# A change to a kernel

A Trainium2 kernel in raw Bass. Each change is traced through the code before it is run; then its result is given, and at the end why.

## The inputs

From the reference program:

~~~python
kernel_name = 'mk_conv_preact_d2_conv_nchw768_32eb48'
~~~

The reference program's inputs, by name, type and shape:

~~~text
x: float32 [2, 768, 64, 64]
L0_conv_in_proj_w: float32 [1536, 768]
L0_conv_conv_w: float32 [1536, 1, 3, 3]
L0_conv_conv_b: float32 [1536]
L0_conv_x_proj_w: float32 [56, 1536]
L0_conv_dt_w: float32 [1, 1536, 48]
L0_conv_dt_b: float32 [1, 1536]
L0_conv_A_log: float32 [1, 1536, 4]
L0_conv_D_param: float32 [1, 1536]
L0_conv_ln_g: float32 [1536]
L0_conv_ln_b: float32 [1536]
L0_conv_out_proj_w: float32 [768, 1536]
L1_conv_W_qkv: float32 [768, 768]
L1_conv_W_out: float32 [768, 768]
L1_conv_temp: float32 [12, 1]
~~~

## The kernel

This version passes the check below. Parts that the changes do not touch are left out, as marked.

~~~python
from contextlib import ExitStack
import concourse.bass as bass
from concourse import mybir
from concourse.alu_op_type import AluOpType as ALU
F32 = mybir.dt.float32
F32R = mybir.dt.float32r
ACT = mybir.ActivationFunctionType
AX = mybir.AxisListType
P = 128
EXPSET = "natural_log_exp_and_others"
SPSET = "softplus"
def wait(eng, sem, value):
    if value > 0:
        eng.wait_ge(sem, value)
# ... lines 15 to 32 left out
def group_norm_scale(vec, pe, act, nc, s, stats, nstat, tmp, psum, quad, eps, scale, bias):
    own, dev, mean_g, var_g = tmp[:, 0:2], tmp[:, 2:3], tmp[:, 3:4], tmp[:, 4:5]
    lg, half = tmp[:, 5:6], tmp[:, 6:7]
    v, p, a = s
    def vector_steps(v0, p0, a0):
        if stats is None:
            nc.vector.tensor_copy(dev, own[:, 0:1]).then_inc(v, 1)
        else:
            nc.vector.bn_aggr(own, stats.rearrange("p n s -> p (n s)")).then_inc(v, 1)
        vec.wait_ge(p, p0 + 1)
        nc.vector.tensor_copy(mean_g, psum[:, 0:1]).then_inc(v, 1)
        vec.wait_ge(v, v0 + 2)
        nc.vector.tensor_sub(dev, own[:, 0:1], mean_g).then_inc(v, 1)
        vec.wait_ge(v, v0 + 3)
        nc.vector.tensor_mul(dev, dev, dev).then_inc(v, 1)
        vec.wait_ge(v, v0 + 4)
        nc.vector.tensor_add(dev, dev, own[:, 1:2]).then_inc(v, 1)
        vec.wait_ge(p, p0 + 2)
        nc.vector.tensor_scalar(var_g, psum[:, 1:2], eps, None, ALU.add).then_inc(v, 1)
        vec.wait_ge(a, a0 + 2)
        nc.vector.tensor_mul(lg, half, half).then_inc(v, 1)
        vec.wait_ge(v, v0 + 7)
        nc.vector.tensor_mul(lg, lg, var_g).then_inc(v, 1)
        vec.wait_ge(v, v0 + 8)
        nc.vector.tensor_scalar(lg, lg, -0.5, 1.5, ALU.mult, ALU.add).then_inc(v, 1)
        vec.wait_ge(v, v0 + 9)
        nc.vector.tensor_mul(scale, lg, half).then_inc(v, 1)
        vec.wait_ge(v, v0 + 10)
        nc.vector.tensor_scalar(bias, mean_g, scale, -1.0, ALU.mult, ALU.mult).then_inc(v, 1)
    def tensor_steps(v0, p0, a0):
        pe.wait_ge(v, v0 + 1)
        nc.tensor.matmul(psum[:, 0:1], quad, own[:, 0:1], start=True, stop=True).then_inc(p, 1)
        pe.wait_ge(v, v0 + 5)
        nc.tensor.matmul(psum[:, 1:2], quad, dev, start=True, stop=True).then_inc(p, 1)
    def scalar_steps(v0, p0, a0):
        act.wait_ge(v, v0 + 6)
        nc.scalar.activation(lg, var_g, ACT.Ln).then_inc(a, 1)
        act.wait_ge(a, a0 + 1)
        nc.scalar.activation(half, lg, ACT.Exp, scale=-0.5).then_inc(a, 1)
    return vector_steps, tensor_steps, scalar_steps
GN_V, GN_P, GN_A = 11, 2, 2
def build(nc, x, win, wout, xpw, dtw, cw, cols, alog, wqkv, wo2, temp, quad_d, pick_d, sel_d, selb_d,
          ident_d, out):
    B, C, H, W = x.shape
    T = H * W
    ROWS = 8
    N = ROWS * W
    CPB = H // ROWS
    NCH = B * CPB
    XT = C // P
    K = win.shape[0]
    NT = NCH * K
    R = dtw.shape[0]
    NS = 4
    PW = W + 2
    XTR = x.rearrange("b (p t) h w -> b p t (h w)", t=XT)
    OUTR = out.rearrange("b (p t) h w -> b p t (h w)", t=XT)
    x1_d = nc.dram_tensor("x1_scratch", [B, P, XT, T], F32).ap()
    woc_d = nc.dram_tensor("wout_scratch", [XT, P, K, P], F32).ap()
    bc_d = nc.dram_tensor("bc_scratch", [NCH, 2 * NS, N], F32).ap()
    q_d = nc.dram_tensor("q_scratch", [B, XT, CPB, P, N], F32).ap()
    with ExitStack() as keep:
        def sbk(name, shape):
            return keep.enter_context(nc.sbuf_tensor(name, shape, F32))
        quad = sbk("quad", [P, P])
        gsc = sbk("gsc", [P, 2 * B])
        gbi = sbk("gbi", [P, 2 * B])
        stats1 = sbk("stats1", [P, CPB * XT, 6])
        sum1 = sbk("sum1", [P, B, CPB * XT])
        sq1 = sbk("sq1", [P, B, CPB * XT])
        gtmp = sbk("gtmp", [P, 12])
# ... lines 104 to 110 left out
def layer0(nc, g):
    (B, C, T, N, ROWS, W, CPB, NCH, XT, K, NT, R, NS, PW) = (
        g[n] for n in "B C T N ROWS W CPB NCH XT K NT R NS PW".split())
    XTR, x1_d, woc_d, bc_d = g["XTR"], g["x1_d"], g["woc_d"], g["bc_d"]
    quad, gsc, gbi, stats1, gtmp = g["quad"], g["gsc"], g["gbi"], g["stats1"], g["gtmp"]
    sum1, sq1 = g["sum1"], g["sq1"]
    DI = K * P
    with ExitStack() as ctx:
        def sb(name, shape):
            return ctx.enter_context(nc.sbuf_tensor(name, shape, F32))
        cwt = sb("conv_w", [P, K, 9])
        colt = sb("cols", [P, 5, K])
        At = sb("A", [P, K * NS])
        xpt = sb("xproj_w", [P, K, 64])
        dtt = sb("dt_w", [64 + R, DI // 2])
        bm = sb("b_m", [P, XT])
        pick = sb("pick", [P, 2])
        ident0 = sb("ident0", [P, P])
        rst = sb("token_rstd", [P, N // P])
        tst = sb("token_stats", [P, 4, N // P])
# ... lines 131 to 241 stand in the diff
        WV = sb("win_v", [P, NW * XT * P + NV * (ROWS + 2) * PW])
        WR = WV[:, 0:NW * XT * P].rearrange("p (s t q) -> p s t q", s=NW, t=XT)
        OR = sb("wout_ring", [P, NO, HALF, P])
# ... lines 245 to 252 stand in the diff
        DL = sb("delta", [P, ND, N])
        DU = sb("du", [P, N])
        SQ = sb("sq", [P, 2, N])
        LS = sb("ln_sums", [P, N])
        CT = sb("conv_part", [P, 2, N])
        RS = sb("ln_rstd", [P, N])
        XD = sb("x_dbl", [P, N])
        JK = ctx.enter_context(nc.sbuf_tensor("sq_out", [P, N], mybir.dt.bfloat16))
        ST = sb("state", [P, K, NS])
        def ps(name, shape):
            return ctx.enter_context(nc.psum_tensor(name, shape, F32))
        p_in, p_cv, p_ln, p_op = (ps("p_" + n, [P, N]) for n in "in cv ln op".split())
        p_dt, p_da = ps("p_dt", [P, 2, N]), ps("p_da", [P, 2, N])
        p_sq, p_y = (p_ln[0:32, :], p_ln[32:64, :]), (p_ln[64:96, :], p_ln[96:P, :])
        def sem(name):
            return ctx.enter_context(nc.semaphore(name))
        s_win = [sem(f"s_win{n}") for n in range(NW)]
        s_wor = [sem(f"s_wor{n}") for n in range(NO)]
        s_xin, s_bw, s_b, s_c = sem("s_xin"), sem("s_bw"), sem("s_b"), [sem("s_c0"), sem("s_c1")]
        s_gv, s_gp, s_ga, s_st = sem("s_gv1"), sem("s_gp1"), sem("s_ga1"), sem("s_st1")
        s_xs = [sem(f"s_xst{n}") for n in range(4)]
        s_xrl = [sem(f"s_xrl{n}") for n in range(NX)]
        s_xrs = [sem(f"s_xrs{n}") for n in range(NX)]
# ... lines 276 to 284 stand in the diff
        NSP = 4
        S_XP, S_LN, S_OP = (12, 13, 14), 31, 31
        S_OV = S_OP + 2
        CL = NCH - 1
# ... lines 289 to 294 stand in the diff
            i = S - lag
            return i if 0 <= i < NT else None
# ... lines 297 to 307 left out
        def half_at(S):
            c, e = divmod(S - S_OP, K)
# ... lines 310 to 312 left out
            return r if not odd and 0 <= r < XT * CL else None
        NPIECE = CPB * XT
# ... lines 315 to 327 stand in the diff
            k = c % CPB
            lo = 0 if c == 0 else (ROWS * k + 1) * W
            hi = T if k == CPB - 1 else (ROWS * (k + 1) + 1) * W
            return lo, hi
        def joint(c):
            return c % CPB == CPB - 1 and c < CL
        def joints(c):
            return max(c, 0) // CPB if not joint(c) else c // CPB + 1
# ... lines 336 to 351 left out
        def rows(ap):
            return ap.rearrange("p (r w) -> p r w", w=W)
        def load_x(eng, c):
            lo, hi = cols_of(c)
            wait(eng, s_inp, K * c)
            eng.dma_start(XN[:, :, 0:hi - lo], XTR[c // CPB, :, :, lo:hi]).then_inc(s_xin, 16)
            if joint(c):
                eng.dma_start(XN[:, :, N - W:N], XTR[c // CPB + 1, :, :, 0:W]).then_inc(s_xin, 16)
        with nc.Block() as block:
            @block.sync
            def _(sp):
                def load_win(i):
                    if i < NT:
                        wait(sp, s_inp, i - NW + 1)
                        sp.dma_start(WR[:, i % NW], g["win"][i % K]).then_inc(s_win[i % NW], 16)
                def load_wout(e):
                    if e < 2 * XT * CL + 4:
                        wait(sp, s_op, e - NO + 1)
                        m, h = divmod(e % (2 * XT), 2)
                        if e >= 2 * XT * CL:
# ... lines 372 to 388 stand in the diff
                    r = out_at(S, S_OV - 1)
                    if r is not None:
                        c, m = divmod(r, XT)
                        b, k = divmod(c, CPB)
                        if r >= NX:
                            sp.wait_ge(s_xrs[r % NX], 16 * (r // NX))
                            sp.wait_ge(s_bn, r - NX + 1)
                        sp.dma_start(XR[:, r % NX, :], XTR[b, :, m, k * N:(k + 1) * N])\
                          .then_inc(s_xrl[r % NX], 16)
                    r = out_at(S, S_OV + 2)
                    if r is not None:
                        c, m = divmod(r, XT)
                        b, k = divmod(c, CPB)
# ... lines 402 to 408 stand in the diff
                        sp.wait_ge(s_xd, c + 1)
                        sp.dma_start(bc_d[c], XD[R:R + 2 * NS, :]).then_inc(s_bw, 16)
                        sp.wait_ge(s_bw, 16 * (c + 1))
                        wait(sp, s_dbu, K * c)
                        sp.dma_start(BB[:].rearrange("p n t -> p (n t)"),
                                     bc_d[c, 0:NS].rearrange("n t -> (n t)").partition_broadcast(P))\
# ... lines 415 to 422 left out
                    if S == NT + 2:
# ... lines 424 to 426 left out
                        for m in range(4):
                            dst = WOA[:, m] if m < 2 else WOB[:, m - 2]
                            sp.dma_start(dst, woc_d[m]).then_inc(s_wol, 16)
                    if S == S_PAIR:
                        sp.wait_ge(s_op, 2 * XT * (CL - 1))
                        for m in range(XT):
                            sp.dma_start(last_x(m), XTR[B - 1, :, m, T - N:T]).then_inc(s_xll, 16)
                for e in range(SLOTS - S_OP + 1, 2 * XT * CL + 4):
                    load_wout(e)
                for r in range(XT * CL, XT * NCH):
                    sp.wait_ge(s_ov, r + 1)
# ... lines 438 to 444 stand in the diff
                    pe.wait_ge(s_xd, i // K + 1)
                    wait(pe, s_delta, i)
                    wait(pe, s_rstd, norms_before(S))
                    for h in range(2):
                        jj = (i % K) // 2
                        nc.tensor.matmul(p_dt[:, h, :], dtt[64 * h:64 * h + R, jj * P:(jj + 1) * P],
# ... lines 451 to 481 stand in the diff
                    pe.wait_ge(s_xe, c + 1)
                    nc.tensor.matmul(p_dt[:, 1, :], fold[:], XD[:], start=True, stop=True).then_inc(s_xf, 1)
                def out_proj(c, m, ks):
# ... lines 485 to 487 left out
                    if ks[0] == 0:
                        wait(pe, s_ov, r)
                    pe.wait_ge(s_wor[e % NO], 16 * (e // NO + 1))
                    for k in ks:
                        last = nc.tensor.matmul(p_op[:], OR[:, e % NO, k - h * HALF, :], ucol(c * K + k),
                                                start=(k == 0), stop=(k == K - 1))
                    if ks[-1] % HALF == HALF - 1:
# ... lines 495 to 501 stand in the diff
                            pe.wait_ge(s_tap, len(TAPS) * NT)
                        else:
                            pe.wait_ge(s_delta, NT)
                            pe.wait_ge(s_rstd, CL)
                    pe.wait_ge(s_y, K * CL + ks[-1] + 1)
                    for k in ks:
                        for m in ms:
                            w = WOA[:, m] if m < 2 else WOB[:, m - 2]
                            last = nc.tensor.matmul(last_bank(m), w[:, k, :], ucol(K * CL + k),
                                                    start=(k == 0), stop=(k == K - 1))
                            if k == K - 1:
                                last.then_inc(s_opl, 1)
                def last_out_proj(m):
                    for h in range(2):
                        e = 2 * XT * CL + 2 * (m - 4) + h
                        pe.wait_ge(s_wor[e % NO], 16 * (e // NO + 1))
                        for k in range(h * HALF, (h + 1) * HALF):
# ... lines 519 to 533 stand in the diff
                    within = new is not None and new >= K
                    inside = new is not None and to_fold is not None
# ... lines 536 to 589 left out
                    for q in range(3):
# ... lines 591 to 596 left out
                        for k in range(4 * q, 4 * q + 4):
                            h = k % 2
                            last = nc.tensor.matmul(p_dt[64 * h:64 * h + 64, 0, :], xpt[:, k, :], ucol(c * K + k),
# ... lines 600 to 608 left out
                pe.wait_ge(s_ov, XT * CL)
                last_out_proj(4)
                last_out_proj(5)
# ... lines 612 to 624 stand in the diff
                        nc.scalar.activation(o, o, ACT.Identity, bias=gbi[:, b + 1:b + 2], scale=gsc[:, b + 1:b + 2])\
                          .then_inc(s_xn, 1)
                def decay(i, n):
                    j = i % K
                    act.wait_ge(s_delta, i + 1)
                    wait(act, s_cm, NS * i + n - 1)
                    nc.scalar.activation(p_da[:, n % 2, :], DL[:, i % ND, :], ACT.Exp,
                                         scale=At[:, j * NS + n:j * NS + n + 1]).then_inc(s_da, 1)
                def keep_state(i, p):
                    act.wait_ge(s_cm, NS * i + 2 * p + 2)
                    nc.scalar.activation(ST[:, i % K, 2 * p:2 * p + 2], p_da[:, :, N - 1], ACT.Copy).then_inc(s_scp, 1)
                def product(i, n):
                    wait(act, s_conv, 2 * (i - 1) + n + 1)
                    nc.scalar.activation(rows(CT[:, n]), win_view(i, 2, 1 + n), ACT.Copy,
                                         scale=cwt[:, i % K, 7 + n:8 + n]).then_inc(s_ct, 1)
                def row_out(i):
# ... lines 641 to 647 stand in the diff
                        act.wait_ge(s_du, i - ND + 1)
                        act.wait_ge(s_da, NS * (i - ND + 1))
                    nc.scalar.activation(DL[:, i % ND, :], p_dt[:, i % 2, :], ACT.Softplus,
                                         bias=dtb[:, i % K:i % K + 1]).then_inc(s_delta, 1)
                def evacuate(i):
                    c, j = divmod(i, K)
                    k = c % CPB
                    wait(act, s_tap, len(TAPS) * (i - NV + 1))
                    wait(act, s_ct, 2 * (i - NV + 1))
                    if c > 0 and k == 0:
                        act.wait_ge(s_hout, houts(i - K))
                        nc.scalar.activation(VS[:, i % NV, 1, 1:1 + W], HA[:, j, 1], ACT.Copy).then_inc(s_hin, 1)
                    if k > 0:
                        act.wait_ge(s_hout, houts(i - K))
                        nc.scalar.activation(VS[:, i % NV, 0:2, 1:1 + W], HA[:, j], ACT.Copy)\
# ... lines 663 to 705 stand in the diff
                        norm1_shift()
                    if S == S_NORM1 + 4:
                        norm1_scale()
                    c = chunk_at(S, S_LN + 2)
                    if c is not None:
                        act.wait_ge(s_rsb, c + 1)
                        wait(act, s_oa, XT * c)
                        nc.scalar.activation(RS[:], norm_bank(c)[:, 1, :], ACT.Copy).then_inc(s_rstd, 1)
# ... lines 714 to 751 left out
                    if c is not None:
                        act.wait_ge(s_xf, c + 1)
                        nc.scalar.activation(XD[:], p_dt[:, 1, :], ACT.Copy).then_inc(s_xd, 1)
                    if S % K == 0 and S < NT:
                        load_norm(S // K)
                    c = chunk_at(S, S_LN + 1)
# ... lines 758 to 764 stand in the diff
                        nc.scalar.preload_act_table_set(SPSET)
                        softplus(pairs[0])
                        softplus(pairs[0] + 1)
                        nc.scalar.preload_act_table_set(EXPSET)
# ... lines 769 to 819 left out
                for r in range(XT * CL, XT * NCH):
                    act.wait_ge(s_ov, r + 1)
                    wait(act, s_bn, r)
                    n = (r % XT) * CPB + CPB - 1
                    nc.scalar.activation(JK[:], last_x(r % XT), ACT.Square, bias=gbi[:, B - 1:B],
# ... lines 825 to 832 stand in the diff
                        gi = G[:, y % NG]
                        pool.wait_ge(s_cm, NS * (y + 1))
                        nc.gpsimd.dma_start(gi[:, 0:2], gi[:, 2:4], accum_op=ALU.add).then_inc(s_ns1[y % NG], 16)
                    b = tile(S, L_CONV + 1)
                    if b is not None:
                        pool.wait_ge(s_ct, 2 * b + 1)
                        pool.wait_ge(s_tap, len(TAPS) * (b + 1))
                        nc.gpsimd.tensor_tensor(ucol(b), ucol(b), CT[:, 0], ALU.add).then_inc(s_conv, 1)
                        pool.wait_ge(s_ct, 2 * b + 2)
                        pool.wait_ge(s_conv, 2 * b + 1)
                        nc.gpsimd.tensor_tensor(ucol(b), ucol(b), CT[:, 1], ALU.add).then_inc(s_conv, 1)
                    if i is not None:
                        pool.wait_ge(s_delta, i + 1)
                        wait(pool, s_dbu, i)
                        nc.gpsimd.tensor_tensor(DU[:], DL[:, i % ND, :], ucol(i), ALU.mult).then_inc(s_du, 1)
                    if i is not None:
                        c = i // K
                        pool.wait_ge(s_du, i + 1)
                        wait(pool, s_y, i - NG + 1)
                        pool.wait_ge(s_b, 16 * (c + 1))
                        nc.gpsimd.tensor_tensor(G[:, i % NG], DU[:].unsqueeze(1).broadcast_to([P, NS, N]),
                                                BB[:], ALU.mult).then_inc(s_dbu, 1)
                    if y is not None:
                        pool.wait_ge(s_ns1[y % NG], 16 * (y // NG + 1))
                        nc.gpsimd.tensor_tensor(gi[:, 0], gi[:, 0], gi[:, 1], ALU.add).then_inc(s_ns2, 1)
                    if y is not None:
                        pool.wait_ge(s_ns2, y + 1)
                        pool.wait_ge(s_skip, y + 1)
                        nc.gpsimd.tensor_tensor(ucol(y), ucol(y), gi[:, 0], ALU.add).then_inc(s_y, 1)
                    i = tile(S, 0)
                    if i is not None:
                        k, j = (i // K) % CPB, i % K
                        if j < NV and k in (0, CPB - 1):
                            wait(pool, s_tap, len(TAPS) * (i - NV + 1))
                            wait(pool, s_ct, 2 * (i - NV + 1))
                            nc.gpsimd.memset(VS[:, i % NV, 0 if k == 0 else ROWS + 1, :], 0.0).then_inc(s_zero, 1)
            @block.vector
            def _(vec):
# ... lines 871 to 881 left out
                def times_c(i, n):
                    vec.wait_ge(s_scan, NS * i + n + 1)
                    vec.wait_ge(s_c[n // 2], 16 * (i // K + 1))
                    nc.vector.tensor_tensor(G[:, i % NG, n], p_da[:, n % 2, :], CB[:, n], ALU.mult).then_inc(s_cm, 1)
                def tap(i, q):
# ... lines 887 to 891 left out
                        vec.wait_ge(s_tap, len(TAPS) * i + q)
# ... lines 893 to 898 stand in the diff
                    nc.vector.scalar_tensor_tensor(rows(dst), win_view(i, dy, dx),
                                                   cwt[:, j, 3 * dy + dx:3 * dy + dx + 1],
                                                   rows(p_cv[:]), ALU.mult, ALU.add).then_inc(s_tap, 1)
                def scale_out(r):
                    vec.wait_ge(s_op, 2 * r + 2)
                    vec.wait_ge(s_rstd, r // XT + 1)
                    nc.vector.tensor_tensor(p_op[:], p_op[:], RS[:], ALU.mult).then_inc(s_oa, 1)
                def residual_add(r):
                    m = r % XT
                    vec.wait_ge(s_oa, r + 1)
                    vec.wait_ge(s_xrl[r % NX], 16 * (r // NX + 1))
                    bb, k = divmod(r // XT, CPB)
# ... lines 911 to 924 stand in the diff
                        scan(a, 1)
# ... lines 926 to 951 left out
                    if c is not None:
# ... lines 953 to 957 left out
                        nc.vector.tensor_scalar(tst[:, 3, :], tcol(c, 5), -0.5, 1.5, ALU.mult, ALU.add)\
                          .then_inc(s_nt, 1)
                        vec.wait_ge(s_nt, 4 * c + 3)
                        nc.vector.tensor_tensor(rst[:], tcol(c, 4), tst[:, 3, :], ALU.mult).then_inc(s_nt, 1)
                    if b is not None:
                        for n in range(3, len(TAPS)):
                            tap(b, n)
# ... lines 965 to 971 stand in the diff
                    nc.vector.tensor_tensor(last_bank(m), last_bank(m), RS[:], ALU.mult).then_inc(s_oa, 1)
                def add_last(r):
# ... lines 974 to 980 stand in the diff
                    scale_last(r)
                    add_last(r)
def layer1(nc, g):
    (B, C, T, N, CPB, XT) = (g[n] for n in "B C T N CPB XT".split())
    x1_d, q_d, OUTR = g["x1_d"], g["q_d"], g["OUTR"]
    quad, gsc, gbi, gtmp = g["quad"], g["gsc"], g["gbi"], g["gtmp"]
    sum1, sq1 = g["sum1"], g["sq1"]
    NH = 12
# ... lines 989 to 992 left out
    with ExitStack() as ctx:
        def sb(name, shape, dtype=F32):
            return ctx.enter_context(nc.sbuf_tensor(name, shape, dtype))
        WX = sb("w_split", [P, XT, XT, 2, P], F32R)
# ... lines 997 to 1000 left out
        RX = sb("x1_ring", [P, NRX, N])
        LT = sb("logits_t", [P, N])
# ... lines 1003 to 1017 left out
        WR = RX[:].rearrange("p s n -> p (s n)")[:, 0:2 * C].rearrange("p (s q o) -> p s q o", s=2, q=XT)
# ... lines 1019 to 1022 left out
        def sem(name):
            return ctx.enter_context(nc.semaphore(name))
# ... lines 1025 to 1654 left out
def kernel(**inputs):
# ... lines 1656 to 1659 left out
    C, DI = 768, 1536
    XT, K = C // P, DI // P
    NH = a["l1_temp"].shape[0]
# ... lines 1663 to 1665 left out
    pick = np.zeros((P, 2, P), np.float32)
# ... lines 1667 to 1694 left out
~~~

## The check

Each version is built for the chip and then run in the instruction-level simulator with its race detector on. The run must end, and the outputs must be finite and agree with the reference within bounds. A version can fail by a data race, a semaphore race, a deadlock, NaN or inf, wrong values, a read of memory that it has not written, or a refusal by the build. The simulator fills memory that was never written with NaN and refuses most reads of bytes that still belong to an earlier tile.

## Change 1, to the kernel above

~~~diff
--- before.py
+++ after.py
@@ -131,111 +131,8 @@
         fold = sb("fold", [P, P])
         ones32 = sb("ones32", [P, 32])
         convb, dtb, Dp, lng, lnb = (colt[:, n, :] for n in range(5))
-        with ExitStack() as c0:
-            NXR = 4
-            xs = c0.enter_context(nc.sbuf_tensor("xstage", [P, NXR, T], F32))
-            stats0 = c0.enter_context(nc.sbuf_tensor("stats0", [P, CPB * XT, 6], F32))
-            wst = c0.enter_context(nc.sbuf_tensor("wstage", [P, K, C], F32))
-            wsg = c0.enter_context(nc.sbuf_tensor("wscaled", [P, K, C], F32))
-            avg = c0.enter_context(nc.sbuf_tensor("avg", [P, P], F32))
-            swap = c0.enter_context(nc.sbuf_tensor("swap", [P, P], F32))
-            pm = c0.enter_context(nc.psum_tensor("pm", [P, 2, 512], F32))
-            pb = c0.enter_context(nc.psum_tensor("pb", [P, 512], F32))
-            pg = c0.enter_context(nc.psum_tensor("pg", [P, 512], F32))
-            s_par = c0.enter_context(nc.semaphore("s_par"))
-            s_wst = c0.enter_context(nc.semaphore("s_wst"))
-            s_xs = [c0.enter_context(nc.semaphore(f"s_xs{n}")) for n in range(NXR)]
-            s_st = c0.enter_context(nc.semaphore("s_st"))
-            s_gv = c0.enter_context(nc.semaphore("s_gv"))
-            s_gp = c0.enter_context(nc.semaphore("s_gp"))
-            s_ga = c0.enter_context(nc.semaphore("s_ga"))
-            s_set = c0.enter_context(nc.semaphore("s_set"))
-            s_wsg = c0.enter_context(nc.semaphore("s_wsg"))
-            s_cm = c0.enter_context(nc.semaphore("s_colmean"))
-            s_bmp = c0.enter_context(nc.semaphore("s_bmp"))
-            s_cen = c0.enter_context(nc.semaphore("s_cen"))
-            s_wod = c0.enter_context(nc.semaphore("s_wod"))
-            s_A = c0.enter_context(nc.semaphore("s_A"))
-            H2 = C // 2
-            dtw2 = g["dtw"].rearrange("r (j two p) -> two r j p", two=2, p=P)
-            params = [(cwt[:], g["cw"]), (colt[:], g["cols"]), (At[:], g["alog"]),
-                      (dtt[0:R, :].rearrange("r (j p) -> r j p", p=P), dtw2[0]),
-                      (dtt[64:64 + R, :].rearrange("r (j p) -> r j p", p=P), dtw2[1]),
-                      (quad[:], g["quad_d"]), (fold[:], g["ident_d"]), (ident0[:], g["ident_d"]),
-                      (swap[0:64, :], g["ident_d"][64:P, :]), (swap[64:P, :], g["ident_d"][0:64, :])]
-            NB = T // 512
-            with nc.Block() as block:
-                @block.sync
-                def _(sp):
-                    for dst, src in params:
-                        sp.dma_start(dst, src).then_inc(s_par, 16)
-                    sp.wait_ge(s_set, 4)
-                    sp.dma_start(xpt[:, :, 0:R + 2 * NS], g["xpw"]).then_inc(s_par, 16)
-                    sp.dma_start(wst[:], g["wout"]).then_inc(s_wst, 16)
-                    for t in range(XT):
-                        wait(sp, s_st, NB * (t - NXR + 1))
-                        sp.dma_start(xs[:, t % NXR, :], XTR[0, :, t, :]).then_inc(s_xs[t % NXR], 16)
-                    sp.wait_ge(s_cen, 2 * K)
-                    for m in range(XT):
-                        sp.dma_start(woc_d[m], wsg[:, :, m * P:(m + 1) * P]).then_inc(s_wod, 16)
-                    sp.wait_ge(s_wod, 16 * XT)
-                norm_vector, norm_tensor, norm_scalar = group_norm_scale(
-                    nc.vector, nc.tensor, nc.scalar, nc, (s_gv, s_gp, s_ga), stats0, NB * XT, gtmp, pg, quad[:],
-                    1e-5, gsc[:, 0:1], gbi[:, 0:1])
-                @block.vector
-                def _(vec):
-                    nc.vector.memset(avg[:], 1.0 / DI).then_inc(s_set, 1)
-                    nc.vector.memset(ones32[:], 1.0).then_inc(s_set, 1)
-                    nc.vector.memset(pick[0:64, 0:1], 0.0)
-                    nc.vector.memset(pick[0:64, 1:2], 1.0 / (32 * DI))
-                    nc.vector.memset(pick[64:P, 0:1], 1.0 / (32 * DI))
-                    nc.vector.memset(pick[64:P, 1:2], 0.0).then_inc(s_set, 1)
-                    nc.vector.memset(xpt[:], 0.0).then_inc(s_set, 1)
-                    for t in range(XT):
-                        if t == XT - 2:
-                            vec.wait_ge(s_cm, 2)
-                            vec.wait_ge(s_wsg, K)
-                            for k in range(K):
-                                for h in range(2):
-                                    o = wsg[:, k, h * H2:(h + 1) * H2]
-                                    nc.vector.tensor_sub(o, o, pm[:, h, 0:H2]).then_inc(s_cen, 1)
-                        vec.wait_ge(s_xs[t % NXR], 16 * (t // NXR + 1))
-                        for q in range(NB):
-                            nc.vector.bn_stats(stats0[:, t * NB + q, :],
-                                               xs[:, t % NXR, q * 512:(q + 1) * 512]).then_inc(s_st, 1)
-                    vec.wait_ge(s_par, 16 * (len(params) + 1))
-                    nc.vector.tensor_add(fold[:], fold[:], swap[:]).then_inc(s_set, 1)
-                    vec.wait_ge(s_st, NB * XT)
-                    norm_vector(0, 0, 0)
-                    vec.wait_ge(s_bmp, 1)
-                    nc.vector.tensor_copy(bm[:], pb[:, 0:XT]).then_inc(s_set, 1)
-                @block.scalar
-                def _(act):
-                    nc.scalar.preload_act_table_set(EXPSET)
-                    act.wait_ge(s_par, 16 * (len(params) + 1))
-                    nc.scalar.activation(At[:], At[:], ACT.Exp).then_inc(s_A, 1)
-                    act.wait_ge(s_A, 1)
-                    nc.scalar.mul(At[:], At[:], -1.0).then_inc(s_A, 1)
-                    act.wait_ge(s_wst, 16)
-                    for k in range(K):
-                        nc.scalar.activation(wsg[:, k, :], wst[:, k, :], ACT.Copy,
-                                             scale=lng[:, k:k + 1]).then_inc(s_wsg, 1)
-                    norm_scalar(0, 0, 0)
-                @block.tensor
-                def _(pe):
-                    pe.wait_ge(s_set, 1)
-                    pe.wait_ge(s_wsg, K)
-                    for h in range(2):
-                        for k in range(K):
-                            last = nc.tensor.matmul(pm[:, h, 0:H2], avg[:], wsg[:, k, h * H2:(h + 1) * H2],
-                                                    start=(k == 0), stop=(k == K - 1))
-                        last.then_inc(s_cm, 1)
-                    for m in range(XT):
-                        for k in range(K):
-                            last = nc.tensor.matmul(pb[:, m:m + 1], wst[:, k, m * P:(m + 1) * P],
-                                                    lnb[:, k:k + 1], start=(k == 0), stop=(k == K - 1))
-                    last.then_inc(s_bmp, 1)
-                    norm_tensor(0, 0, 0)
+        H2 = C // 2
+        NB = T // 512
         NW, NO, NV, NX, NG, ND = 2, 2, 3, 2, 3, 5
         NU = 3 * K + 4
         HALF = K // 2
@@ -245,8 +142,8 @@
         VS = WV[:, NW * XT * P:].rearrange("p (s r w) -> p s r w", s=NV, r=ROWS + 2)
         HA = sb("halo", [P, K, 2, W])
         UY = sb("uy", [P, NU, N])
-        BB = sb("B_bc", [P, NS, N])
-        CB = sb("C_bc", [P, NS, N])
+        BC = sb("bc", [P, 2 * NS, N])
+        BB, CB = BC[:, 0:NS, :], BC[:, NS:2 * NS, :]
         XN = sb("xn", [P, XT, N + W])
         XR = sb("x_res", [P, NX, N])
         G = sb("g_ring", [P, NG, NS, N])
@@ -276,9 +173,9 @@
         (s_xn, s_inp, s_row, s_rowev, s_vev, s_hin, s_hout, s_tap0, s_tap, s_silu, s_xp, s_xd, s_dt,
          s_delta, s_du, s_dbu, s_da, s_scan, s_scp, s_cm, s_skip,
          s_ns2, s_y, s_sq, s_ln, s_ls, s_rsb, s_e2, s_var, s_vare, s_lv, s_rs0, s_nt,
-         s_rstd, s_op, s_ov, s_bn, s_pad, s_zero, s_oa, s_xe, s_xf, s_ct, s_conv) = (sem("q_" + n) for n in (
+         s_rstd, s_op, s_ov, s_bn, s_zero, s_oa, s_xe, s_xf, s_ct, s_conv) = (sem("q_" + n) for n in (
              "xn inp row rowev vev hin hout tap0 tap silu xp xd dt delta du dbu da "
-             "scan scp cm skip ns2 y sq ln ls rsb e2 var vare lv rs0 nt rstd op ov bn pad "
+             "scan scp cm skip ns2 y sq ln ls rsb e2 var vare lv rs0 nt rstd op ov bn "
              "zero oa xe xf ct conv").split())
         s_ns1 = [sem(f"q_ns1_{n}") for n in range(NG)]
         L_CONV, S_SP, L_CH, L_SCAN, L_Y, L_SQ = 2, 15, 16, 17, 18, 19
@@ -289,6 +186,23 @@
         S_PAIR = K * CL + L_SQ
         SLOTS = K * CL + S_LN + 3
         s_wol, s_opl, s_xll, s_xsl = sem("q_wol"), sem("q_opl"), sem("q_xll"), sem("q_xsl")
+        s_set = sem("q_set")
+        WT = UY[:, 18:36, :].rearrange("p c n -> p (c n)").rearrange("p (k m) -> p k m", k=K)
+        WSTORE = woc_d.rearrange("m p k q -> p k m q")
+        XRAW = G[:].rearrange("p g s n -> p (g s) n")
+        swap, lngd = XD[:, 0:P], XD[:, P:P + K]
+        dtw2 = g["dtw"].rearrange("r (j two p) -> two r j p", two=2, p=P)
+        params = [(At[:], g["alog"]), (cwt[:], g["cw"]), (quad[:], g["quad_d"]), (fold[:], g["ident_d"]), (ident0[:], g["ident_d"]),
+                  (swap[0:64, :], g["ident_d"][64:P, :]), (swap[64:P, :], g["ident_d"][0:64, :]),
+                  (dtt[0:R, :].rearrange("r (j p) -> r j p", p=P), dtw2[0]),
+                  (dtt[64:64 + R, :].rearrange("r (j p) -> r j p", p=P), dtw2[1])]
+        PAR = 16 * (len(params) + 1)
+        WIN = 32
+        WST = WIN + 16 * K
+        SET_X, SET_C, SET_L, SET_F, SET_B = 1, 6, 7, 8, 9
+        S_CEN = 3
+        BM, PM = 1, 3
+        NX0 = XT - 1
         WOA = XN[:].rearrange("p t n -> p (t n)")[:, 0:2 * K * P].rearrange("p (m k q) -> p m k q", m=2, k=K)
         WOB = WV[:, 0:2 * K * P].rearrange("p (m k q) -> p m k q", m=2, k=K)
         def tile(S, lag):
@@ -315,13 +229,24 @@
         S_NORM1 = NPIECE // 2 + 1
         def stage(n):
             return UY[:, NU - 4 + n % 4, :]
+        def stage0(t):
+            return (UY[:, 0:8, :], UY[:, 8:16, :], XRAW[:, 0:8, :], BC[:])[t % 4]
+        def xs_count(n):
+            return n // 4 + 1 + (2 if n % 4 < XT - 4 else 1)
+        def bank_in(i):
+            return p_op if i < 2 * K and i % 2 else p_in
+        def same_bank(i):
+            return i - 2 if i <= 2 * K else i - 1
+        norm0_vector, norm0_tensor, norm0_scalar = group_norm_scale(
+            nc.vector, nc.tensor, nc.scalar, nc, (s_gv, s_gp, s_ga), stats1[:], CPB * XT, gtmp, p_op, quad[:],
+            1e-5, gsc[:, 0:1], gbi[:, 0:1])
         def houts(i):
             return max(min(i + 1, NT - K), 0)
         def hins(i):
             return max(i + 1 - K, 0)
         def zeros(i):
             b, r = divmod(i, CPB * K)
-            return 2 * NV * b + min(r + 1, NV) + min(max(r + 1 - (CPB - 1) * K, 0), NV)
+            return 1 + 2 * NV * b + min(r + 1, NV) + min(max(r + 1 - (CPB - 1) * K, 0), NV)
         def first_rows(i):
             return min(i + 1, K)
         def cols_of(c):
@@ -372,17 +297,35 @@
                             m += XT - 2
                         sp.dma_start(OR[:, e % NO], woc_d[m, :, h * HALF:(h + 1) * HALF, :])\
                           .then_inc(s_wor[e % NO], 16)
+                sp.dma_start(colt[:], g["cols"]).then_inc(s_wol, 16)
+                sp.dma_start(WT, g["wout"]).then_inc(s_wol, 16)
+                sp.dma_start(stage0(0).rearrange("p c n -> p (c n)"), XTR[0, :, 0, :]).then_inc(s_xs[0], 16)
+                for dst, src in params:
+                    sp.dma_start(dst, src).then_inc(s_xll, 16)
+                sp.wait_ge(s_set, SET_X)
+                sp.dma_start(xpt[:, :, 0:R + 2 * NS], g["xpw"]).then_inc(s_xll, 16)
+                for t in range(1, XT):
+                    wait(sp, s_st, NB * (t - 3))
+                    sp.dma_start(stage0(t).rearrange("p c n -> p (c n)"), XTR[0, :, t, :]).then_inc(s_xs[t % 4], 16)
+                load_x(sp, 0)
                 for i in range(NW - 1):
                     load_win(i)
-                load_wout(0)
+                lo, hi = cols_of(1)
+                sp.dma_start(XRAW[:, 0:XT, 0:hi - lo], XTR[0, :, :, lo:hi]).then_inc(s_xsl, 16)
                 for S in range(SLOTS):
-                    if S == 0:
-                        load_x(sp, 0)
                     load_win(S + NW - 1)
+                    if 0 <= S - S_CEN - 1 < K:
+                        k = S - S_CEN - 1
+                        sp.wait_ge(s_set, SET_B + 2 * (k + 1))
+                        sp.dma_start(WSTORE[:, k], WT[:, k, :].rearrange("p (m q) -> p m q", q=P)).then_inc(s_wol, 16)
+                    if S == S_OP - 1:
+                        sp.wait_ge(s_wol, WST)
+                        load_wout(0)
                     for n in (2 * S, 2 * S + 1):
                         if n < NPIECE:
                             t, k = divmod(n, CPB)
-                            wait(sp, s_st, n - 3)
+                            if n > 3:
+                                sp.wait_ge(s_st, NPIECE + n - 3)
                             sp.dma_start(stage(n), XTR[1, :, t, k * N:(k + 1) * N]).then_inc(s_xs[n % 4], 16)
                     if S >= S_OP:
                         load_wout(S - S_OP + 1)
@@ -402,7 +345,7 @@
                         sp.wait_ge(s_ov, r + 1)
                         sp.dma_start(x1_d[b, :, m, k * N:(k + 1) * N], XR[:, r % NX, :])\
                           .then_inc(s_xrs[r % NX], 16)
-                    if S % K == K - 1 and S < NT - 1:
+                    if S % K == K - 1 and K <= S < NT - 1:
                         load_x(sp, (S + 1) // K)
                     c = chunk_at(S, S_XP[2] + 1)
                     if c is not None:
@@ -438,7 +381,7 @@
                     sp.dma_start(x1_d[B - 1, :, r % XT, T - N:T], last_x(r % XT)).then_inc(s_xsl, 16)
                 for n in range(NX):
                     sp.wait_ge(s_xrs[n], 16 * ((XT * CL - n + NX - 1) // NX))
-                sp.wait_ge(s_xsl, 16 * XT)
+                sp.wait_ge(s_xsl, 16 + 16 * XT)
             @block.tensor
             def _(pe):
                 def delta_pair(i, S):
@@ -451,31 +394,28 @@
                                          XD[64 * h:64 * h + R, :], start=True, stop=True).then_inc(s_dt, 1)
                 def first_row(i):
                     pe.wait_ge(s_win[i % NW], 16 * (i // NW + 1))
-                    pe.wait_ge(s_xn, 1)
-                    wait(pe, s_vev, i)
-                    wait(pe, s_hout, houts(i - 1))
+                    wait(pe, s_rowev, i)
                     for t in range(XT):
-                        last = nc.tensor.matmul(p_in[:, 0:W], WR[:, i % NW, t, :], XN[:, t, 0:W],
+                        if i == 0:
+                            pe.wait_ge(s_xn, t + 1)
+                        last = nc.tensor.matmul(p_ln[:, 0:W], WR[:, i % NW, t, :], XN[:, t, 0:W],
                                                 start=(t == 0), stop=(t == XT - 1))
                     last.then_inc(s_row, 1)
                 def in_proj(i, fold_of, pair_of, S):
                     c, j = divmod(i, K)
                     lo, hi = cols_of(c)
                     pe.wait_ge(s_win[i % NW], 16 * (i // NW + 1))
-                    pe.wait_ge(s_xn, c + 1 + joints(c))
-                    wait(pe, s_vev, i)
-                    wait(pe, s_hout, houts(i - 1))
-                    off = 0
-                    if c == 0:
-                        off = W
-                        pe.wait_ge(s_rowev, first_rows(i))
+                    pe.wait_ge(s_xn, NX0 + c + 1 + joints(c))
+                    wait(pe, s_vev, same_bank(i) + 1)
+                    wait(pe, s_hout, houts(same_bank(i)))
+                    off = W if c == 0 else 0
                     n = N if joint(c) else hi - lo - off
                     for t in range(XT):
                         if t == 1 and fold_of is not None:
                             fold_xproj(fold_of)
                         if t == 3 and pair_of is not None:
                             delta_pair(pair_of, S)
-                        last = nc.tensor.matmul(p_in[:, 0:n], WR[:, i % NW, t, :], XN[:, t, off:off + n],
+                        last = nc.tensor.matmul(bank_in(i)[:, 0:n], WR[:, i % NW, t, :], XN[:, t, off:off + n],
                                                 start=(t == 0), stop=(t == XT - 1))
                     last.then_inc(s_inp, 1)
                 def fold_xproj(c):
@@ -495,7 +435,7 @@
                         last.then_inc(s_op, 1)
                 def last_products(ms, ks):
                     if ks[0] == 0:
-                        pe.wait_ge(s_wol, 16 * 4)
+                        pe.wait_ge(s_wol, WST + 16 * 4)
                         if ms[0] == 0:
                             pe.wait_ge(s_vev, NT)
                             pe.wait_ge(s_hout, houts(NT - 1))
@@ -519,15 +459,30 @@
                             last = nc.tensor.matmul(last_bank(m), OR[:, e % NO, k - h * HALF, :], ucol(K * CL + k),
                                                     start=(k == 0), stop=(k == K - 1))
                         last.then_inc(s_op, 1)
+                pe.wait_ge(s_wol, WIN)
+                for m in range(XT):
+                    for k in range(K):
+                        last = nc.tensor.matmul(p_dt[:, 1, m:m + 1], WT[:, k, m * P:(m + 1) * P], lnb[:, k:k + 1],
+                                                start=(k == 0), stop=(k == K - 1))
+                last.then_inc(s_opl, 1)
+                pe.wait_ge(s_set, SET_L)
+                for h in range(2):
+                    for k in range(K):
+                        last = nc.tensor.matmul(p_da[:, h, 0:H2], lngd[:, k:k + 1].broadcast_to([P, P]),
+                                                WT[:, k, h * H2:(h + 1) * H2], start=(k == 0), stop=(k == K - 1))
+                    last.then_inc(s_opl, 1)
+                pe.wait_ge(s_xll, PAR)
+                norm0_tensor(0, 0, 0)
+                pe.wait_ge(s_set, SET_F)
                 for S in range(SLOTS):
                     if S == S_NORM1 + 1:
-                        pe.wait_ge(s_gv, 1)
+                        pe.wait_ge(s_gv, GN_V + 1)
                         nc.tensor.matmul(p_op[:, 0:1], quad[:], gtmp[:, 0:1], start=True, stop=True).then_inc(s_gp, 1)
                     if S == S_NORM1 + 3:
-                        pe.wait_ge(s_ga, 4)
+                        pe.wait_ge(s_ga, GN_A + 4)
                         nc.tensor.matmul(p_op[:, 1:2], quad[:], gtmp[:, 2:3], start=True, stop=True).then_inc(s_gp, 1)
                     if S == S_OP:
-                        pe.wait_ge(s_ga, 13)
+                        pe.wait_ge(s_ga, GN_A + 13)
                     pairs = pairs_at(S)
                     new = tile(S, 0)
                     to_fold = chunk_at(S, S_XP[2] + 1)
@@ -612,13 +567,31 @@
             @block.scalar
             def _(act):
                 nc.scalar.preload_act_table_set(EXPSET)
-                act.wait_ge(s_pad, 1)
+                act.wait_ge(s_zero, 1)
+                act.wait_ge(s_wol, WIN)
+                act.wait_ge(s_xll, PAR)
+                nc.scalar.activation(At[:], At[:], ACT.Exp).then_inc(s_lv, 1)
+                act.wait_ge(s_lv, 1)
+                nc.scalar.mul(At[:], At[:], -1.0).then_inc(s_lv, 1)
+                act.wait_ge(s_lv, 2)
+                norm0_scalar(0, 0, 0)
+                act.wait_ge(s_gv, GN_V)
                 def load_norm(c):
                     lo, hi = cols_of(c)
-                    act.wait_ge(s_xin, 16 * (c + 1 + joints(c)))
                     b = c // CPB
                     o = XN[:, :, 0:hi - lo]
-                    nc.scalar.activation(o, o, ACT.Identity, bias=gbi[:, b:b + 1], scale=gsc[:, b:b + 1])\
+                    if c == 0:
+                        act.wait_ge(s_xin, 16)
+                        for t in range(XT):
+                            nc.scalar.activation(o[:, t], o[:, t], ACT.Identity, bias=gbi[:, 0:1], scale=gsc[:, 0:1])\
+                              .then_inc(s_xn, 1)
+                        return
+                    if c == 1:
+                        act.wait_ge(s_xsl, 16)
+                        act.wait_ge(s_inp, K)
+                    else:
+                        act.wait_ge(s_xin, 16 * (c + joints(c)))
+                    nc.scalar.activation(o, XRAW[:, 0:XT, 0:hi - lo] if c == 1 else o, ACT.Identity, bias=gbi[:, b:b + 1], scale=gsc[:, b:b + 1])\
                       .then_inc(s_xn, 1)
                     if joint(c):
                         o = XN[:, :, N - W:N]
@@ -641,7 +614,7 @@
                     wait(act, s_tap, len(TAPS) * (i - NV + 1))
                     wait(act, s_ct, 2 * (i - NV + 1))
                     act.wait_ge(s_row, first_rows(i))
-                    nc.scalar.activation(VS[:, i % NV, 1, 1:1 + W], p_in[:, 0:W], ACT.Copy).then_inc(s_rowev, 1)
+                    nc.scalar.activation(VS[:, i % NV, 1, 1:1 + W], p_ln[:, 0:W], ACT.Copy).then_inc(s_rowev, 1)
                 def softplus(i):
                     act.wait_ge(s_dt, i + 1)
                     if i >= ND:
@@ -663,43 +636,43 @@
                           .then_inc(s_hin, 1)
                     act.wait_ge(s_inp, i + 1)
                     nr = ROWS - 1 if k == CPB - 1 else ROWS
-                    nc.scalar.activation(VS[:, i % NV, 2:2 + nr, 1:1 + W], rows(p_in[:, 0:nr * W]), ACT.Copy)\
+                    nc.scalar.activation(VS[:, i % NV, 2:2 + nr, 1:1 + W], rows(bank_in(i)[:, 0:nr * W]), ACT.Copy)\
                       .then_inc(s_vev, 1)
                     if k < CPB - 1:
                         wait(act, s_hin, hins(i))
-                        nc.scalar.activation(HA[:, j], rows(p_in[:, N - 2 * W:N]), ACT.Copy).then_inc(s_hout, 1)
+                        nc.scalar.activation(HA[:, j], rows(bank_in(i)[:, N - 2 * W:N]), ACT.Copy).then_inc(s_hout, 1)
                     elif c < CL:
                         wait(act, s_hin, hins(i))
-                        nc.scalar.activation(HA[:, j, 1], p_in[:, N - W:N], ACT.Copy).then_inc(s_hout, 1)
+                        nc.scalar.activation(HA[:, j, 1], bank_in(i)[:, N - W:N], ACT.Copy).then_inc(s_hout, 1)
                 def norm1_shift():
                     own_m, own_v, dev, mean = gtmp[:, 0:1], gtmp[:, 1:2], gtmp[:, 2:3], gtmp[:, 3:4]
-                    act.wait_ge(s_gp, 1)
+                    act.wait_ge(s_gp, GN_P + 1)
                     nc.scalar.activation(mean, p_op[:, 0:1], ACT.Copy).then_inc(s_ga, 1)
                     nc.scalar.activation(dev, p_op[:, 0:1], ACT.Identity, bias=own_m, scale=-1.0).then_inc(s_ga, 1)
-                    act.wait_ge(s_ga, 2)
+                    act.wait_ge(s_ga, GN_A + 2)
                     nc.scalar.activation(gtmp[:, 7:8], dev, ACT.Square).then_inc(s_ga, 1)
-                    act.wait_ge(s_ga, 3)
+                    act.wait_ge(s_ga, GN_A + 3)
                     nc.scalar.activation(dev, gtmp[:, 7:8], ACT.Identity, bias=own_v).then_inc(s_ga, 1)
                 def norm1_scale():
                     mean, var, lg, half, t = (gtmp[:, n:n + 1] for n in range(3, 8))
                     scale, bias = gsc[:, 1:2], gbi[:, 1:2]
-                    act.wait_ge(s_gp, 2)
+                    act.wait_ge(s_gp, GN_P + 2)
                     nc.scalar.activation(var, p_op[:, 1:2], ACT.Copy, bias=1e-5).then_inc(s_ga, 1)
-                    act.wait_ge(s_ga, 5)
+                    act.wait_ge(s_ga, GN_A + 5)
                     nc.scalar.activation(lg, var, ACT.Ln).then_inc(s_ga, 1)
-                    act.wait_ge(s_ga, 6)
+                    act.wait_ge(s_ga, GN_A + 6)
                     nc.scalar.activation(half, lg, ACT.Exp, scale=-0.5).then_inc(s_ga, 1)
-                    act.wait_ge(s_ga, 7)
+                    act.wait_ge(s_ga, GN_A + 7)
                     nc.scalar.activation(t, half, ACT.Square).then_inc(s_ga, 1)
-                    act.wait_ge(s_ga, 8)
+                    act.wait_ge(s_ga, GN_A + 8)
                     nc.scalar.activation(lg, t, ACT.Copy, scale=var).then_inc(s_ga, 1)
-                    act.wait_ge(s_ga, 9)
+                    act.wait_ge(s_ga, GN_A + 9)
                     nc.scalar.activation(t, lg, ACT.Copy, bias=1.5, scale=-0.5).then_inc(s_ga, 1)
-                    act.wait_ge(s_ga, 10)
+                    act.wait_ge(s_ga, GN_A + 10)
                     nc.scalar.activation(scale, t, ACT.Copy, scale=half).then_inc(s_ga, 1)
-                    act.wait_ge(s_ga, 11)
+                    act.wait_ge(s_ga, GN_A + 11)
                     nc.scalar.activation(t, mean, ACT.Copy, scale=scale).then_inc(s_ga, 1)
-                    act.wait_ge(s_ga, 12)
+                    act.wait_ge(s_ga, GN_A + 12)
                     nc.scalar.activation(bias, t, ACT.Copy, scale=-1.0).then_inc(s_ga, 1)
                 for S in range(SLOTS):
                     if S == S_NORM1 + 2:
@@ -758,7 +731,7 @@
                     if c is not None:
                         act.wait_ge(s_vare, c + 1)
                         nc.scalar.activation(tcol(c, 4), tst[:, 2, :], ACT.Ln).then_inc(s_lv, 1)
-                        act.wait_ge(s_lv, c + 1)
+                        act.wait_ge(s_lv, c + 3)
                         nc.scalar.activation(tcol(c, 4), tcol(c, 4), ACT.Exp, scale=-0.5).then_inc(s_rs0, 1)
                     pairs = pairs_at(S)
                     if len(pairs) == 1 and S % 4 == 1:
@@ -825,8 +798,8 @@
                                          scale=gsc[:, B - 1:B], accum_out=sq1[:, B - 1, n:n + 1]).then_inc(s_bn, 1)
             @block.gpsimd
             def _(pool):
-                nc.gpsimd.memset(VS, 0.0).then_inc(s_pad, 1)
-                pool.wait_ge(s_pad, 1)
+                nc.gpsimd.memset(VS, 0.0).then_inc(s_zero, 1)
+                pool.wait_ge(s_zero, 1)
                 for S in range(SLOTS):
                     y, i = tile(S, L_Y), tile(S, L_CH)
                     if y is not None:
@@ -893,6 +866,8 @@
                     dst = p_cv[:]
                     if q == len(TAPS) - 1:
                         dst = ucol(i)
+                        if i == 18:
+                            vec.wait_ge(s_wol, WST)
                         if i >= NU:
                             cf, jf = divmod(i - NU, K)
                             vec.wait_ge(s_op, 2 * XT * cf + 2 * XT - (1 if jf < HALF else 0))
@@ -911,14 +886,40 @@
                     nc.vector.scalar_tensor_tensor(XR[:, r % NX, :], p_op[:], bm[:, m:m + 1], XR[:, r % NX, :],
                                                    ALU.add, ALU.add,
                                                    accum_out=sum1[:, bb, m * CPB + k:m * CPB + k + 1]).then_inc(s_ov, 1)
+                nc.vector.memset(xpt[:], 0.0).then_inc(s_set, 1)
+                nc.vector.memset(ones32[:], 1.0).then_inc(s_set, 1)
+                nc.vector.memset(pick[0:64, 0:1], 0.0).then_inc(s_set, 1)
+                nc.vector.memset(pick[0:64, 1:2], 1.0 / (32 * DI)).then_inc(s_set, 1)
+                nc.vector.memset(pick[64:P, 0:1], 1.0 / (32 * DI)).then_inc(s_set, 1)
+                nc.vector.memset(pick[64:P, 1:2], 0.0).then_inc(s_set, 1)
+                vec.wait_ge(s_wol, WIN)
+                nc.vector.tensor_scalar(lngd, lng, 1.0 / DI, None, ALU.mult).then_inc(s_set, 1)
+                for t in range(XT):
+                    vec.wait_ge(s_xs[t % 4], 16 * (t // 4 + 1))
+                    for q in range(NB):
+                        nc.vector.bn_stats(stats1[:, t * NB + q, :], stage0(t)[:, q, :]).then_inc(s_st, 1)
+                    if t == XT - 2:
+                        vec.wait_ge(s_xll, PAR)
+                        nc.vector.tensor_add(fold[:], fold[:], swap).then_inc(s_set, 1)
+                        vec.wait_ge(s_opl, BM)
+                        nc.vector.tensor_copy(bm[:], p_dt[:, 1, 0:XT]).then_inc(s_set, 1)
+                vec.wait_ge(s_st, NPIECE)
+                norm0_vector(0, 0, 0)
                 for S in range(SLOTS):
                     for n in (2 * S - 2, 2 * S - 1):
                         if 0 <= n < NPIECE:
-                            vec.wait_ge(s_xs[n % 4], 16 * (n // 4 + 1))
+                            vec.wait_ge(s_xs[n % 4], 16 * xs_count(n))
                             nc.vector.bn_stats(stats1[:, n, :], stage(n)).then_inc(s_st, 1)
                     if S == S_NORM1:
-                        vec.wait_ge(s_st, NPIECE)
+                        vec.wait_ge(s_st, 2 * NPIECE)
                         nc.vector.bn_aggr(gtmp[:, 0:2], stats1[:].rearrange("p n s -> p (n s)")).then_inc(s_gv, 1)
+                    if 0 <= S - S_CEN < K:
+                        k = S - S_CEN
+                        vec.wait_ge(s_opl, PM)
+                        for h in range(2):
+                            o = WT[:, k, h * H2:(h + 1) * H2]
+                            nc.vector.scalar_tensor_tensor(o, o, lng[:, k:k + 1], p_da[:, h, 0:H2],
+                                                           ALU.mult, ALU.subtract).then_inc(s_set, 1)
                     a, b, r = tile(S, L_SCAN), tile(S, L_CONV), out_at(S, S_OV)
                     if a is not None:
                         scan(a, 0)
@@ -965,7 +966,7 @@
                 def scale_last(r):
                     m = r % XT
                     if m < 4:
-                        vec.wait_ge(s_opl, 2 * (m // 2) + m % 2 + 1)
+                        vec.wait_ge(s_opl, PM + 2 * (m // 2) + m % 2 + 1)
                     else:
                         vec.wait_ge(s_op, 2 * XT * CL + 2 * (m - 4) + 2)
                     vec.wait_ge(s_rstd, NCH)
@@ -974,7 +975,7 @@
                     m = r % XT
                     n = m * CPB + CPB - 1
                     vec.wait_ge(s_oa, r + 1)
-                    vec.wait_ge(s_xll, 16 * XT)
+                    vec.wait_ge(s_xll, PAR + 16 * XT)
                     nc.vector.scalar_tensor_tensor(last_x(m), last_bank(m), bm[:, m:m + 1], last_x(m), ALU.add, ALU.add,
                                                    accum_out=sum1[:, B - 1, n:n + 1]).then_inc(s_ov, 1)
                 for r in range(XT * CL, XT * NCH):
~~~

### Trace

1. Hunks in order.
   - The setup block (stats0, xstage, pm, pb, pg, its semaphores) is removed; H2 and NB stay.
   - BB and CB become halves of one tensor BC.
   - `s_pad` goes and its increment moves to `s_zero`.
   - New views appear: WT on UY columns 18:36, XRAW on G, swap and lngd on XD, and the constants PAR, WIN, WST.
   - `stage0`, `xs_count`, `bank_in`, `same_bank` and the norm-0 closures are added; `zeros` gains 1.
   - SP gets a preamble of loads, the chunk-1 load into XRAW, WSTORE writes and later gates.
   - PE moves first_row to p_ln, alternates p_in and p_op, and gets a preamble.
   - ACT gets its preamble, a new load_norm, and shifted counts for s_ga, s_gp and s_lv.
   - Pool swaps the pad semaphore. Vector gets its preamble, the centring of WT, and shifted s_st, s_opl and s_xll counts.

2. Sizes. C=768 gives XT=6, and K=12. `stage0` pairs `UY[:, 0:8, :]` with a whole T row, so T=8N. With NB=T//512 and bn_stats over N columns, N=512, W=64, CPB=8, NB=8, NPIECE=48. NU=40. WT takes 18·512=9216=K·C elements, which fits. `stage(n)` takes columns 36 to 39. The stage0 areas 0:8 and 8:16 and WT at 18:36 are disjoint. XRAW is 3·4=12 columns of N; BC is 8 columns.

3. Removed s_pad. `memset(VS, 0.0).then_inc(s_zero, 1)` is waited on by Pool and by ACT with `s_zero, 1`, and `zeros` starts with `1 +`. The counts agree. `s_lv` takes two increments in the ACT preamble and the later wait becomes `c + 3`, which also agrees.

4. Parameters. `params` has 9 entries and xpw makes 10, so PAR=160. xpw waits `s_set, SET_X` =1, the xpt memset. Vector's s_set order is 1 (xpt), 2 to 6, 7 (lngd, SET_L), 8 (fold, SET_F), 9 (bm, SET_B). These match. swap sits on XD 0:128 and lngd on 128:140, so they are disjoint. colt and WT are gated by `s_wol` =32, both loads in full.

5. Staging of the first batch through four slots, on SP: `for t in range(1, XT): wait(sp, s_st, NB * (t - 3))`.
   - t=1, 2, 3: the values are -16, -8 and 0, so no wait. Targets are UY 8:16, `XRAW[:, 0:8, :]` and BC.
   - t=4: waits 8, so tile 0's statistics are done; target UY 0:8.
   - t=5: waits 16, so tile 1's statistics are done; target UY 8:16.
   The slot reuse inside the loop is sound. SP leaves the loop knowing only s_st>=16.

6. The next SP lines are `load_x(sp, 0)`, `load_win(0)`, then `sp.dma_start(XRAW[:, 0:XT, 0:hi - lo], XTR[0, :, :, lo:hi]).then_inc(s_xsl, 16)`. Question: is tile 2, which lives in XRAW columns 0 to 7, finished before this write? cols_of(1) gives lo=576 and hi=1088, so 512 columns in each of XRAW 0 to 5 are rewritten. load_x has `wait(eng, s_inp, K * c)` with c=0, which does nothing. load_win(0) waits on s_inp at -1, which also does nothing. No s_st wait stands in between, and the hunk is contiguous here.

7. The reader on the other side: Vector, t=2, waits `s_xs[2] >= 16` and runs `bn_stats(stats1[:, 16 + q, :], stage0(2)[:, q, :])` for q=0..7, raising s_st from 16 to 24. SP is free at 16, before the first of these has to start. The q=0..5 reads of XRAW and the chunk-1 DMA's write are therefore ordered by nothing. The DMA that fills XRAW with tile 2 is not ordered against the new one by its own completion either: SP never waits on s_xs[2], and s_st>=16 shows only that tiles 0 and 1 landed. The Trainium skill's page "DMA: Bandwidth & Descriptors" says that two DMAs through the same engine are not ordered and that only the completion semaphore orders them. So both a write against a write and a write against reads are open. Covering the reads would need s_st at 24.

8. Does anything make it harmless? The chunk-1 load sits behind tiles 4 and 5, xn and win in the queue, so timing would usually leave tile 2 read already. That is issue order and speed, not an order. Values would probably come right in one run, but a race detector working from waits sees an unordered pair.

9. The s_xs counters. s_xs[0] takes t=0, t=4 and then n=0; `xs_count(0)`=3, waiting 48. SP at S=0 issues n=0 and n=1 with `if n > 3` as the only gate, so no wait. Vector waits `s_xs[0] >= 32` for t=4 while n=0 can be in flight on the same semaphore. The same skill page warns that two DMAs in flight sharing one semaphore can let the earlier threshold pass on the later one's increments. Likewise s_xs[1] with t=5 and n=1. This is a second fault, of the semaphore kind. It is issued after the XRAW load in SP's order.

10. Remaining places.
   - G as XRAW against its later use: load_norm(1) reads XRAW at S=12 on ACT, while the first G write by Pool follows s_du and s_delta from softplus at S=15 on ACT, later on that FIFO engine. That closes.
   - BC against the first B load: that DMA waits s_xd>=1, which lies downstream of norm 0 and all 48 statistics.
   - stats1 reuse: piece 0 of batch 1 overwrites stats1 after norm0_vector, whose waits cover bn_aggr's completion.

11. PSUM. in_proj uses p_op only for odd i below 24, and the second norm touches p_op at S=26, so they do not overlap in plan. `same_bank(24)`=22 and `same_bank(25)`=24 name the last users of p_in correctly. norm0 finishes with p_op before s_xn can rise, since ACT waits `s_gv, GN_V`. p_da's column means are read under `s_opl, PM` =3. bm is read from p_dt under `s_opl` >=1 in a bank that matmuls revisit only after s_xd. WT centring runs S=3 to 14 with two increments each, matching `SET_B + 2 * (k + 1)`; tap 18 waits WST before reusing UY 18, and WST=32+192 counts every store.

12. Weighing. The operands look legal and no wait cycle appears. Two ordering faults stand: the chunk-1 DMA into XRAW against tile 2's bn_stats and load, and the shared s_xs counters. The XRAW write comes first in SP's stream and touches data directly, so the forecast is a data race, with a semaphore race as the alternative.

Verdict before the run: it fails with a data race (chance of passing: 8 in 100).

### Result

The version failed with a data race.

~~~text
RaceCondition: Single-core race (core 0)
WRITE(g_ring) without proper synchronization with prior op READ(g_ring) which is DVE instruction #24, but this WRITE is only synchronized with DVE instructions through #23. The current op is SDMA packets on HWDGE queue of SP (qSPDynamicHW) engines 0,1,2,3,4,5,6,7,8,9,10,11,12,13,14,15 (#20 on engine 0).
Prior Instruction I-20264 : DVE BNStats wait:S[s_xst2]>=16 out=[dt.float32@stats1_set+96:[[288, 128], [1, 6]]] in=[dt.float32@g_ring_set:[[6144, 128], [1, 512]]]  update:S[s_st1]++1
Current Instruction I-75 :  SP DMACopy out=[dt.float32@g_ring_set:[[6144, 128], [512, 6], [1, 512]]] in=[dt.float32@in_x_set+576:[[4096, 768], [1, 1], [1, 512]]] queue=qSPDynamicHW mode=Copy oob_is_err=True cce_op=AluOpType.bypass single_packet=False ant_dge_precooked=False  update:S[q_xsl]+=16
~~~

## Trying a fix

Steps 6 and 7 found this: I-75 is the chunk-1 load into `XRAW`, and I-20264, DVE #24, the q=0 read of tile 2. `s_st` at 16 reaches only #23, after seven set-up instructions. Waiting for `NPIECE` also closes step 9's shared `s_xs` counts.

~~~diff
--- before.py
+++ after.py
@@ -311,4 +311,5 @@
                 for i in range(NW - 1):
                     load_win(i)
+                sp.wait_ge(s_st, NPIECE)
                 lo, hi = cols_of(1)
                 sp.dma_start(XRAW[:, 0:XT, 0:hi - lo], XTR[0, :, :, lo:hi]).then_inc(s_xsl, 16)
~~~

At 48 all six tiles have landed and been read, so neither the XRAW write nor the later stage loads on the four `s_xs` semaphores can meet earlier uses. No cycle arises: every load that Vector and PE need for those 48 statistics is issued before the wait. What remains is a fault that this race hid, in the reuse of G, BC or XD or in a left-out line; the printed counts agree. Chance of passing: 80 in 100.

The patched version passed the check.

The run confirms that the wait cures the race; the patched version was not run on a chip. For `XRAW` alone it over-orders: 24 covers all of tile 2, so the chunk-1 load gives up its overlap with the statistics of tiles 3 to 5. The loads n=0 and n=1 need `s_st` at 33 and 41, the counts that show Vector past its waits for tiles 4 and 5. A wait for 48 covers both, and it could stand before the slot loop instead, with a wait for 22 or 24 before the `XRAW` load. No run tested the `s_xs` part alone.

## Why change 1 failed

The rule, from the message, is that a write needs synchronization with the earlier read of those bytes. Before the change, the tiles were staged in a separate `xstage`, whose slots only the staging loop refilled.

A second rule concerns a wait for at least a count: an increment that it did not count, and that could fill the count in place of one that it counted, must be ordered after the wait, or after the increments that it counted.

A chip could be harmed: the Trainium skill's page on DMA says that only the completion semaphore orders dependent DMAs, and no line of the failing version orders this one after Vector's reads. How often values would go wrong is not run.

The trace in hindsight. The forecast was right. Steps 6 and 7 decided it.

Step 7, "Covering the reads would need s_st at 24": the q=0..5 reads that the write overlaps end at 22; 24 covers the whole tile.

Step 11, "matmuls revisit only after s_xd": `fold_xproj` writes `p_dt[:, 1, :]` after `s_xe`, before `s_xd` rises.

Step 8's "usually" is a guess on timing. Step 10's softplus at S=15 rests on left-out `pairs_at`.

Step 9's second fault, t=4 with n=0 and t=5 with n=1, was reported by no run. In the patched version both loads follow the wait for `NPIECE`, 48, so their increments come after those that Vector's waits counted.

To carry over. When a staging area is moved into a buffer that another DMA then refills, check that the refilling queue waits for the readers of every staged tile there, not just those whose slots the staging loop reuses.
